# A change to a kernel

A Trainium2 kernel in raw Bass. Each change is traced through the code before it is run; then its result is given, and at the end why.

## The inputs

From the reference program:

~~~python
kernel_name = 'mk_recurrent_d4_jaxref_r8_efa8a8'
~~~

The reference program's inputs, by name, type and shape:

~~~text
L0_attn_x: float32 [2, 512, 256]
L0_attn_w_qkv: float32 [256, 6144]
L0_attn_w_o: float32 [2048, 256]
L0_ffn_gate_w: float32 [256, 8]
L0_ffn_w1: float32 [8, 256, 1024]
L0_ffn_b1: float32 [8, 1024]
L0_ffn_w2: float32 [8, 1024, 256]
L0_ffn_b2: float32 [8, 256]
L0_ffn_wd: float32 [8, 256, 32]
L0_ffn_wu: float32 [8, 32, 256]
L0_ffn_sw1: float32 [256, 1024]
L0_ffn_sb1: float32 [1024]
L0_ffn_sw2: float32 [1024, 256]
L0_ffn_sb2: float32 [256]
L0_ffn_swd: float32 [256, 32]
L0_ffn_swu: float32 [32, 256]
L1_attn_time_first: float32 [256]
L1_attn_time_mix_k: float32 [1, 1, 256]
L1_attn_time_mix_v: float32 [1, 1, 256]
L1_attn_time_mix_r: float32 [1, 1, 256]
L1_attn_xx: float32 [1, 1, 256]
L1_attn_aa: float32 [1, 1, 256]
L1_attn_bb: float32 [1, 1, 256]
L1_attn_pp: float32 [1, 1, 256]
L1_attn_w_key: float32 [256, 256]
L1_attn_w_value: float32 [256, 256]
L1_attn_w_rec: float32 [256, 256]
L1_attn_w_out: float32 [256, 256]
L1_ffn_weight: float32 [256, 256]
L1_ffn_scale_weight: float32 [256]
L1_ffn_bias: float32 [256]
L2_attn_w_qkv: float32 [256, 768]
L2_attn_w_dense: float32 [256, 256]
L2_ffn_Wg: float32 [8, 256, 256]
L2_ffn_Wu: float32 [8, 256, 256]
L2_ffn_Wd: float32 [8, 256, 256]
L2_ffn_Wr: float32 [256, 8]
L2_ffn_temperature: float32 [1]
L3_attn_wq: float32 [256, 256]
L3_attn_wk: float32 [256, 256]
L3_attn_wv: float32 [256, 256]
L3_attn_wo: float32 [256, 256]
L3_attn_lq1: float32 [32]
L3_attn_lk1: float32 [32]
L3_attn_lq2: float32 [32]
L3_attn_lk2: float32 [32]
L3_ffn_W1: float32 [1024, 256]
L3_ffn_W2: float32 [256, 1024]
L3_ffn_W3: float32 [1024, 256]
~~~

## The kernel

This version passes the check below. Parts that the changes do not touch are left out, as marked.

~~~python
from contextlib import ExitStack
import numpy as np
import concourse.bass as bass
from concourse import mybir
F32 = mybir.dt.float32
I32 = mybir.dt.int32
F32R = mybir.dt.float32r
ALU = mybir.AluOpType
ACT = mybir.ActivationFunctionType
AX = mybir.AxisListType
P = 128
B, S, D = 2, 512, 256
T = B * S
NT = T // P
DC = D // P
ST = S // P
LN_EPS = 1e-5
NH, DH = 16, 128
NE, CAP, FF, RANK = 8, 160, 1024, 32
NF = FF // P
SLOTS = 2 * CAP
# ... lines 22 to 32 left out
H3, G3 = 8, 16
# ... lines 34 to 37 left out
def constants():
# ... lines 39 to 53 left out
    c[:, C_SEL:C_SEL + 2] = (i[:, None] // G3) % 2 == np.arange(2)[None, :]
# ... lines 55 to 71 left out
def build(nc, a, out, layers=4):
    ctx = ExitStack()
    with ctx:
        def sem(name):
            return ctx.enter_context(nc.semaphore(name))
        def sb(name, shape, dt=F32):
            return ctx.enter_context(nc.sbuf_tensor(name, shape, dt))
        def twinned(name, shape):
# ... lines 80 to 86 stand in the diff
        s_tok = twinned("s_tok", [P, NT, D])
        g_tok = sb("g_tok", [P, NT, D])
        con = sb("con", [P, C_END])
        ones = sb("ones", [P, P])
        ones_r = sb("ones_r", [P, P])
        stats = sb("stats", [P, NT, 6])
        meanvar = sb("meanvar", [P, NT, 2])
# ... lines 94 to 97 left out
        arenaB = twinned("arenaB", [P, 16384])
        arenaC = twinned("arenaC", [P, 12800])
        arenaD = twinned("arenaD", [P, 2 * (WPACK + 2 * D)])
        small = twinned("small", [P, 1536])
        def part(arena, at, n, **kw):
            v = arena[:, at:at + n]
            return v.rearrange(kw.pop("r"), **kw) if "r" in kw else v
        vals = part(arenaB, 0, NH * T, r="p (h t) -> p h t", h=NH)
        wqkv = [part(arenaC, 768 * q, 768, r="p (c w) -> p c w", c=DC) for q in range(2)]
        wo = part(arenaC, 1536, NH * D, r="p (h d) -> p h d", h=NH)
        qT = [part(arenaC, 5632 + 1024 * q, T) for q in range(2)]
        kT = [part(arenaC, 7680 + 1024 * q, T) for q in range(2)]
        vT = [part(arenaC, 9728 + 1024 * q, T) for q in range(2)]
        acc = [part(arenaC, 11776 + S * b, S) for b in range(B)]
# ... lines 112 to 115 left out
        acc_hi = [part(arenaD, 5632 + S * b, S) for b in range(B)]
# ... lines 117 to 128 left out
        xe = [part(arenaC, 5632 + 768 * q, 768, r="p (s d) -> p s d", s=3) for q in range(2)]
        xeT = [part(arenaC, 640 * q, 640, r="p (c n) -> p c n", c=DC) for q in range(2)]
        hE = part(arenaC, 1280, NF * SLOTS, r="p (f n) -> p f n", f=NF)
        aE = arenaC[0:RANK, 3840:3840 + SLOTS]
        yE = [part(arenaC, 7168 + 768 * q, 768, r="p (s d) -> p s d", s=3) for q in range(2)]
        wexp_hi = [part(arenaC, 8704, 4096), part(arenaB, 0, 4096)]
# ... lines 135 to 137 left out
        hE_hi = part(arenaB, 4096, NF * SLOTS, r="p (f n) -> p f n", f=NF)
        xeT_lo = [part(arenaB, 6656 + 640 * q, 640, r="p (c n) -> p c n", c=DC) for q in range(2)]
        hS = part(arenaB, 0, NF * T, r="p (f t) -> p f t", f=NF)
        sw = part(arenaB, 8192, DC * FF + NF * D + DC * RANK + NF + D)
# ... lines 142 to 145 left out
        hS_hi = [part(arenaD, WPACK + 2 * D, NF * S, r="p (f t) -> p f t", f=NF), part(arenaC, 0, NF * S, r="p (f t) -> p f t", f=NF)]
        sb2 = sw[:, WPACK:WPACK + D]
        swu = arenaB[0:RANK, 12616:12616 + D]
        aS = arenaB[0:RANK, 12872:12872 + T]
        got = [part(arenaC, 8704 + NT * D * k, NT * D, r="p (t d) -> p t d", t=NT) for k in range(2)]
        gate = part(small, 0, DC * NE, r="p (c e) -> p c e", c=DC)
        gate_hi = part(small, 1440, DC * NE, r="p (c e) -> p c e", c=DC)
        lgT = arenaC[0:NE, 0:T]
# ... lines 154 to 157 left out
        before = part(small, 336, 128, r="p (t k e) -> p t k e", t=NT, k=2)
# ... lines 159 to 173 left out
        w_rwkv = part(arenaB, 13896, 4 * DC * D, r="p (i c o) -> p i c o", i=4, c=DC)
        w_lin = part(arenaC, 4160, DC * D, r="p (c o) -> p c o", c=DC)
        lin_scale, lin_bias = part(arenaC, 4672, D), part(arenaC, 4928, D)
        vec = part(small, 756, 16, r="p (i c) -> p i c", i=8)
        offs = part(small, 772, 6, r="p (i c) -> p i c", i=3)
        mixed = part(arenaB, 0, 3 * DC * T, r="p (i c t) -> p i c t", i=3, c=DC)
        kk, vv, rr = (part(arenaB, 6144 + 2048 * i, DC * T, r="p (c t) -> p c t", c=DC) for i in range(3))
        first = part(small, 780, 16, r="p (i c b) -> p i c b", i=4, c=DC)
        w_qkv2 = part(arenaC, 0, DC * (768 + E2), r="p (c n) -> p c n", c=DC)
        w_dense = part(arenaC, 1552, DC * D, r="p (c n) -> p c n", c=DC)
        w_qkv3 = part(arenaC, 2064, DC * 768, r="p (c n) -> p c n", c=DC)
        w_out3 = part(arenaD, 1536, DC * D, r="p (c n) -> p c n", c=DC)
        qkv2 = part(arenaB, 0, NT * 768, r="p (t n) -> p t n", t=NT)
        rot = part(arenaB, 6144, 1024, r="p (t h e) -> p t h e", t=4, h=H2)
        prod = part(arenaB, 7168, 1024, r="p (t h e) -> p t h e", t=4, h=H2)
        ctx_tok = part(arenaB, 8192, NT * D, r="p (t n) -> p t n", t=NT)
        ctxT = part(arenaB, 10240, DC * T, r="p (c t) -> p c t", c=DC)
        tree = part(arenaB, 12288, 1024)
        sc2 = part(arenaB, 13312, 256, r="p (s u m) -> p s u m", s=2, u=2)
        mx2 = part(arenaB, 13568, 128, r="p (s m) -> p s m", s=2)
        wexp2 = [part(arenaD, 1536 * q, 1536, r="p (i c n) -> p i c n", i=3, c=DC) for q in range(2)]
        w_qkv2_hi = part(arenaC, 10752, DC * (768 + E2), r="p (c n) -> p c n", c=DC)
        wexp2_hi = [m.rearrange("p (i c n) -> p i c n", i=3, c=DC)
                    for m in (arenaB[:, 13696:15232], xn[:, 0:6, :].rearrange("p t d -> p (t d)"))]
        gu_hi = [part(arenaC, 6208, DC * T, r="p (f t) -> p f t", f=DC), part(arenaD, 3072, DC * T, r="p (f t) -> p f t", f=DC)]
        gu = [part(arenaC, 8704 + 2048 * q, DC * T, r="p (f t) -> p f t", f=DC) for q in range(2)]
        gs = [part(arenaC, 5184 + 512 * q, S) for q in range(2)]
# ... lines 201 to 204 left out
        xlo3 = part(arenaC, 0, DC * T, r="p (c t) -> p c t", c=DC)
        w_qkv3_hi = part(arenaB, 0, DC * 768, r="p (c n) -> p c n", c=DC)
        w_gate3_hi = part(arenaB, 1536, DC * FF, r="p (c n) -> p c n", c=DC)
        w_up3_hi = part(arenaB, 3584, DC * FF, r="p (c n) -> p c n", c=DC)
        w_gate3 = part(arenaD, 3072, DC * FF, r="p (c n) -> p c n", c=DC)
        w_up3 = part(arenaD, 5120, DC * FF, r="p (c n) -> p c n", c=DC)
        w_down3 = part(arenaD, 7168, NF * D, r="p (f d) -> p f d", f=NF)
# ... lines 212 to 218 stand in the diff
        yT3 = part(arenaC, 0, DC * T, r="p (c t) -> p c t", c=DC)
        q3T = g_tok[:, :, :].rearrange("p a d -> p (a d)").rearrange("p (c t) -> p c t", c=DC)
        kz = [s_tok[:, :, :].rearrange("p a d -> p (a d)").rearrange("p (c t) -> p c t", c=DC),
              part(arenaB, 5632, DC * T, r="p (c t) -> p c t", c=DC)]
        hid3 = part(arenaB, 8192, NF * T, r="p (f t) -> p f t", f=NF)
        sq3 = part(arenaD, 0, 1024, r="p (q n) -> p q n", q=2)
# ... lines 225 to 228 left out
        lam = part(small, 1420, 8)
# ... lines 230 to 232 left out
        rows_d = nc.dram_tensor("rows", (NE * SLOTS, D), F32, kind="Internal").ap()
# ... lines 234 to 283 left out
        gate3_ready, up3_ready, silu3_done, hid3_done = sem("gate3_ready"), sem("up3_ready"), sem("silu3_done"), sem("hid3_done")
        sc3_ready, exp3_done, causal_done, av_ready, norm3_done = sem("sc3_ready"), sem("exp3_done"), sem("causal_done"), sem("av_ready"), sem("norm3_done")
# ... lines 286 to 290 left out
        XLO = [xlo, None, xlo, xlo3]
# ... lines 292 to 295 left out
        HID_BANKS = 4
# ... lines 297 to 300 left out
        block = ctx.enter_context(nc.Block())
        @block.sync
        def _(sp):
# ... lines 304 to 309 left out
            sp.dma_start(lam_in[:, :, :], a["lam"].to_broadcast([P, 128]).rearrange("p (i n) -> p i n", i=4)).then_inc(lam_in_s, 16)
# ... lines 311 to 313 left out
            sp.dma_start(slots_d.rearrange("(p n) d -> p n d", p=P),
                         arenaB[:, 0:NE * SLOTS // P * D].rearrange("p (n d) -> p n d", d=D)).then_inc(slots_zero, 16)
# ... lines 316 to 364 left out
            if layers > 1:
                sp.dma_start(w_rwkv, a["w_rwkv"].rearrange("p (i c o) -> p i c o", i=4, c=DC)).then_inc(w1_in, 16)
                sp.dma_start(part(arenaC, 4160, DC * D), a["w_lin"]).then_inc(wlin_in, 16)
                sp.dma_start(lin_scale, a["lin_scale"].to_broadcast([P, D])).then_inc(wlin_in, 16)
                sp.dma_start(lin_bias, a["lin_bias"].to_broadcast([P, D])).then_inc(wlin_in, 16)
            if layers > 2:
                sp.wait_ge(x_done, NT // 2)
                sp.dma_start(part(arenaD, 7168, NF * D), a["w_down3"]).then_inc(wff3_in, 16)
                sp.dma_start(part(arenaC, 0, 2064), a["w2"]).then_inc(w2_in, 16)
# ... lines 374 to 387 left out
                sp.dma_start(part(arenaC, 2064, 1536), a["w3"][:, 0:1536]).then_inc(w3_in, 16)
# ... lines 389 to 405 left out
        def _(pool):
            pool.memset(mhalf[:, :], -0.5).then_inc(filled, 1)
            pool.memset(ones[:, :], 1.0).then_inc(filled, 1)
            pool.memset(arenaB[:, 0:NE * SLOTS // P * D], 0.0).then_inc(filled, 1)
# ... lines 410 to 417 left out
            def rotary_attention():
                def heads(s0, which):
                    return qkv2[:, 4 * s0:4 * s0 + 4, which * D:(which + 1) * D]
                def table(at, half=None):
                    v = con[:, at:at + D]
# ... lines 423 to 429 left out
                for which in range(2):
                    v = heads(1, which)
# ... lines 432 to 434 left out
                    link(pool.tensor_tensor(v, v, r3, ALU.add))
                link(pool.memset(sc2[:, 0, 1, :], 4.0 * BLOCKED))
                for s0, u0 in ((0, 0), (1, 0), (1, 1)):
                    link(pool.tensor_tensor(p3, heads(s0, 0), heads(u0, 1), ALU.mult))
                    src = p3.rearrange("p t (h e) -> p (t h) e", h=H2)
                    for lv, w in enumerate((8, 4, 2, 1)):
# ... lines 441 to 443 left out
                        link(pool.tensor_tensor(dst, src[:, :, 0:w], src[:, :, w:2 * w], ALU.add))
# ... lines 445 to 447 left out
                for s0 in range(2):
# ... lines 449 to 452 left out
                    pool.tensor_tensor(ctx_tok[:, 4 * s0:4 * s0 + 4, :], r3, p3, ALU.add).then_inc(ctx_done, 1)
# ... lines 454 to 456 left out
            def split_qkv(h, q, turn):
                pool.wait_ge(wqkv_in[q], 16 * turn + 16)
                pool.tensor_tensor(r(wqkv_hi[q]), wqkv[q], ones[:, 0:1].unsqueeze(1).to_broadcast([P, DC, 3 * DH]), ALU.mult
# ... lines 460 to 462 left out
            def rest_k(h, q, b):
                sl = slice(b * S, (b + 1) * S)
                pool.wait_ge(kfull_done, 2 * h + b + 1)
                pool.tensor_tensor(r(klo[q][:, sl]), klo[q][:, sl], rounded(kT[q][:, sl]), ALU.subtract).then_inc(klo_done, 1)
            def split_sums(h, b):
                pool.wait_ge(acc_done, ACC0 + 8 * h + 4 * b + 4)
                pool.tensor_tensor(r(acc_hi[b]), acc[b], ones[:, 0:1].to_broadcast([P, S]), ALU.mult).then_inc(acc_rounded, 1)
                pool.wait_ge(acc_rounded, 2 * h + b + 1)
                pool.tensor_tensor(r(acc[b]), acc[b], rounded(acc_hi[b]), ALU.subtract).then_inc(acc_split, 1)
            def head(h, q, turn, first=False):
# ... lines 473 to 483 left out
            head(0, 0, 1, first=True)
            with pool.Fori(0, NH // 2 - 2) as pair:
                head(2 * pair + 1, 1, pair + 1)
                head(2 * pair + 2, 0, pair + 2)
            head(NH - 3, 1, NH // 2 - 1)
# ... lines 489 to 521 left out
            def split_flat(n, v, hi):
                pool.tensor_tensor(r(hi), v, ones[:, 0:1].to_broadcast([P, v.shape[1]]), ALU.mult).then_inc(wq_rounded, 1)
                pool.wait_ge(wq_rounded, n)
                pool.tensor_tensor(r(v), v, rounded(hi), ALU.subtract).then_inc(wq_split, 1)
            if layers > 2:
                pool.wait_ge(w2_in, 16)
                split_flat(1, part(arenaC, 0, DC * (768 + E2)), part(arenaC, 10752, DC * (768 + E2)))
                pool.wait_ge(had_copied, 4)
                for stage, (src, dst) in enumerate([(had_b, w_down3), (w_down3, had_b), (had_b, w_down3)]):
                    step = 1 << stage
                    v = [m.rearrange("p (u two w) d -> p u two (w d)", two=2, w=step) for m in (src, dst)]
                    pool.tensor_tensor(v[1][:, :, 0], v[0][:, :, 0], v[0][:, :, 1], ALU.add).then_inc(had_done, 1)
# ... lines 534 to 537 left out
            if layers > 3:
                pool.wait_ge(w3_in, 32)
                split_flat(2, part(arenaC, 2064, DC * 768), part(arenaB, 0, DC * 768))
                for i in (1, 0):
                    if i == 0:
                        rsqrt(3)
                    for n in range(2):
                        pool.wait_ge(ff3_rounded, 4 * (1 - i) + 2 * n + 2)
                        v, h = part(arenaD, 3072 + 2048 * i + 1024 * n, 1024), part(arenaB, 1536 + 2048 * i + 1024 * n, 1024)
                        pool.tensor_tensor(r(v), v, rounded(h), ALU.subtract).then_inc(ff3_split, 1)
                for t in range(NT):
                    pool.wait_ge(qkv_done, 2 * NT + 2 * t + 2)
                    if t >= 2:
                        pool.wait_ge(ms_done, t - 1)
                    pool.tensor_tensor(sq3[:, t % 2, :], qk3[:, t, :], qk3[:, t, :], ALU.mult).then_inc(sq_done, 1)
                pool.wait_ge(rms_done, 1)
# ... lines 554 to 562 stand in the diff
        def _(pe):
            def turn_xn(layer):
                pe.wait_ge(con_in, 16)
                for t in range(NT):
                    pe.wait_ge(xn_done, NT * layer + t + 1)
                    for c in range(DC):
                        o = bank[t // 2][:, (t % 2) * 256 + c * P:(t % 2) * 256 + (c + 1) * P]
                        mm = pe.transpose(o, xn[:, t, c * P:(c + 1) * P], ident)
                    mm.then_inc(turn_ready, 1)
# ... lines 572 to 577 left out
            def logits_rows():
                pe.wait_ge(gate_split, 1)
                for b in range(B):
                    for c in range(DC):
                        lhs, rhs = [m[:, c, :] for m in (gate_hi, gate)], [m[:, c, b * S:(b + 1) * S] for m in (xnT, xlo)]
                        product(pe, bank[b][0:NE, :], lhs, rhs, c == 0, False)
                        mm = pe.matmul(bank[b][0:NE, :], r(lhs[1]), r(rhs[1]), start=False, stop=c == DC - 1)
                    mm.then_inc(lgT_ready, 1)
            def logits_turn():
                pe.wait_ge(lgT_done, 2)
                for t in range(NT):
                    mm = pe.transpose(bank[2][:, t * NE:(t + 1) * NE], lgT[:, t * P:(t + 1) * P], ident[0:NE, 0:NE])
                mm.then_inc(logits_ready, 1)
            def places():
                pe.wait_ge(oh_done, 1)
                pe.matmul(bank[7][:, 0:128], con[:, C_TRI:C_TRI + P], oh.rearrange("p t k e -> p (t k e)"), start=True, stop=False)
                pe.matmul(bank[7][:, 0:128], ones[:, :], before.rearrange("p t k e -> p (t k e)"), start=False, stop=True
                          ).then_inc(place_ready, 1)
            PROJ = [(0, 0), (1, 0), (0, 1), (1, 1), (2, 0), (2, 1)]
            def project_tile(h, q, n, first=False):
# ... lines 598 to 604 left out
                for c in range(DC):
                    mm = product(pe, bank[n % 3][:, :], [m[q][:, c, w * DH:(w + 1) * DH] for m in (wqkv_hi, wqkv)],
                                 [m[:, c, b * S:(b + 1) * S] for m in (xnT, xlo)], c == 0, c == DC - 1)
                mm.then_inc(proj_ready, 1)
            def score(h, q, n):
                b = n // ST
                if n % ST == 0:
# ... lines 612 to 616 left out
            def colsum(h, b, whole=False):
                pe.wait_ge(vals_done, 2 * h + b + 1)
                if whole:
                    pe.wait_ge(acc_done, ACC0 + 8 * h + 4 * b + 4)
                    pe.matmul(bank[7][:, :], ones[:, :], acc[b], start=True, stop=True).then_inc(colsum_ready, 1)
# ... lines 622 to 625 left out
            def head(h, q, first=False, last=False):
# ... lines 627 to 647 left out
            head(0, 0, first=True)
            with pe.Fori(0, NH // 2 - 1) as pair:
                head(2 * pair + 1, 1)
                head(2 * pair + 2, 0)
            head(NH - 1, 1, last=True)
# ... lines 653 to 655 left out
            for t in range(NT):
# ... lines 657 to 660 left out
                for h in range(NH):
# ... lines 662 to 664 left out
                    mm = pe.matmul(bank[t // 2][:, (t % 2) * D:(t % 2 + 1) * D], vals[:, h, t * P:(t + 1) * P], wo[:, h, :],
                                   start=(h == 0), stop=(h == NH - 1))
                mm.then_inc(s_ready, 1)
            pe.wait_ge(s_done, NT // 2)
            def turn(e, pair, q):
                pe.wait_ge(xe_in[q], 32 * pair + 32)
                pe.wait_ge(xeT_done, 2 * e + 2)
                for c in range(DC):
                    for s, rows in enumerate(SROWS):
                        mm = pe.transpose(bank[c][:, s * P:s * P + rows], xe[q][0:rows, s, c * P:(c + 1) * P],
                                          ident[0:rows, 0:rows])
                    mm.then_inc(xeT_ready, 1)
            def hidden(e, q):
                pe.wait_ge(w_split, 4 * e + 2)
                pe.wait_ge(xeT_done, TURN0 + 2 * e + 2)
                for n in range(NF + 1):
# ... lines 681 to 685 left out
                    for c in range(DC):
                        w = [m[q][:, c, f * P:(f + 1) * P] if n else v[q][:, c, :] for m, v in ((w1_hi, wd_hi), (w1, wd))]
                        mm = product(pe, bank[2 + n % HID_BANKS][0:P if n else RANK, 0:SLOTS], w,
                                     [m[q][:, c, :] for m in (xeT, xeT_lo)], c == 0, c == DC - 1)
                    mm.then_inc(hid_ready, 1)
            def rows_of(e, turn, q):
                pe.wait_ge(w2exp0_in[q], 48 * turn + 48)
                for s, rows in enumerate(SROWS):
# ... lines 694 to 703 left out
                    mm = pe.matmul(o, aE[:, s * P:s * P + rows], wu[q], start=False, stop=True)
                    if s:
                        mm.then_inc(y_ready, 1)
# ... lines 707 to 719 left out
            for b in range(B):
                for f in range(NF + 1):
# ... lines 722 to 724 left out
                    for c in range(DC):
                        w = [m[:, c, f * P:(f + 1) * P] if f < NF else v[:, c, :] for m, v in ((sw1_hi, swd_hi), (sw1, swd))]
                        mm = product(pe, bank[n % 4][0:P if f < NF else RANK, :], w, [m[:, c, b * S:(b + 1) * S] for m in (xnT, xlo)],
                                     c == 0, c == DC - 1)
                    mm.then_inc(shid_ready, 1)
            pe.wait_ge(shid_done, B * (NF + 1))
# ... lines 731 to 733 left out
            for t in range(NT):
                b = t // ST
                o = bank[4 + t // 2][:, (t % 2) * D:(t % 2 + 1) * D]
                for f in range(NF):
                    if t % ST == 0:
                        pe.wait_ge(hS_split, NF * b + f + 1)
                    product(pe, o, [hS_hi[b][:, f, t % ST * P:(t % ST + 1) * P], hS[:, f, t * P:(t + 1) * P]],
                            [m[:, f, :] for m in (sw2_hi, sw2)], f == 0, False)
                pe.matmul(o, aS[:, t * P:(t + 1) * P], swu, start=False, stop=True).then_inc(sh_ready, 1)
            def token_major(lhs, w, first_bank, free, ready):
                for t in range(NT):
                    if free and t % 2 == 0:
                        free(t // 2)
                    for c in range(DC):
                        mm = pe.matmul(bank[first_bank + t // 2][:, (t % 2) * D:(t % 2 + 1) * D], lhs[:, c, t * P:(t + 1) * P],
                                       w[:, c, :], start=(c == 0), stop=(c == DC - 1))
                    mm.then_inc(ready, 1)
            def qkv_rows(w, w_hi, layer):
                for t in range(NT):
# ... lines 753 to 758 left out
                    for o, w0, n in ((bank[b0][:, :], 0, 512), (bank[b0 + 1][:, 0:n1], 512, n1)):
                        for c in range(DC):
                            mm = product(pe, o, [m[:, c, t * P:(t + 1) * P] for m in (xnT, XLO[layer])],
                                         [m[:, c, w0:w0 + n] for m in (w_hi, w)], c == 0, c == DC - 1)
                    mm.then_inc(qkv_ready, 1)
            if layers > 1:
# ... lines 765 to 767 left out
                for i in (0, 2, 1):
                    for b in range(B):
                        pe.wait_ge(mix_done, B * (0, 2, 1)[i] + b + 1)
                        for o in range(DC):
                            if n >= 4:
                                pe.wait_ge(kr_done, n - 3)
                            for c in range(DC):
                                mm = pe.matmul(bank[4 + n % 4][:, :], w_rwkv[:, i, c, o * P:(o + 1) * P],
                                               mixed[:, i, c, b * S:(b + 1) * S], start=(c == 0), stop=(c == DC - 1))
                            mm.then_inc(kvr_ready, 1)
# ... lines 778 to 789 left out
            if layers > 2:
# ... lines 791 to 794 left out
                def gate_up(e, q):
                    pe.wait_ge(gateup_split, e + 1)
                    for n in range(4):
                        f, b = n // 2, n % 2
                        for i, (rdy, done) in enumerate(((gate_ready, silu2_done), (up_ready, gu_done))):
                            pe.wait_ge(done, 4 * e + n + 1)
                            for c in range(DC):
                                mm = product(pe, bank[2 * i + n % 2][:, :], [m[q][:, i, c, f * P:(f + 1) * P] for m in (wexp2_hi, wexp2)],
                                             [m[:, c, b * S:(b + 1) * S] for m in (xnT, xlo)], c == 0, c == DC - 1)
                            mm.then_inc(rdy, 1)
                def down(e, q):
                    pe.wait_ge(gu_split, 4 * e + 4)
                    pe.wait_ge(down_split, e + 1)
                    for t in range(NT):
                        if t % 2 == 0:
                            pe.wait_ge(e2_done, 8 * e + t + 2)
                        for f in range(DC):
                            mm = product(pe, bank[4 + t // 2][:, (t % 2) * D:(t % 2 + 1) * D], [m[q][:, f, t * P:(t + 1) * P] for m in (gu_hi, gu)],
                                         [m[q][:, 2, f, :] for m in (wexp2_hi, wexp2)], f == 0, f == DC - 1)
                        mm.then_inc(e2_ready, 1)
# ... lines 815 to 823 left out
                for t in range(NT):
                    for c in range(DC):
                        mm = pe.transpose(bank[t // 2][:, (t % 2) * 256 + c * P:(t % 2) * 256 + (c + 1) * P],
                                          ctx_tok[:, t, c * P:(c + 1) * P], ident)
                    mm.then_inc(ctxT_ready, 1)
# ... lines 829 to 831 left out
            if layers > 3:
# ... lines 833 to 836 left out
                def turn_qk(t):
# ... lines 838 to 841 left out
                    for j in range(4):
                        mm = pe.transpose(bank[4 + t % 4][:, j * P:(j + 1) * P], qk3[:, t, j * P:(j + 1) * P], ident)
                    mm.then_inc(qkT_ready, 1)
                pe.wait_ge(ff3_split, 4)
                for n in range(2 * NF):
                    f, b = n // 2, n % 2
                    for i, (w, rdy, done) in enumerate((((w_gate3_hi, w_gate3), gate3_ready, silu3_done),
# ... lines 849 to 851 left out
                        for c in range(DC):
                            mm = product(pe, bank[2 * i + n % 2][:, :], [m[:, c, f * P:(f + 1) * P] for m in w],
                                         [m[:, c, b * S:(b + 1) * S] for m in (xnT, xlo3)], c == 0, c == DC - 1)
                        mm.then_inc(rdy, 1)
                    if n >= 6 and n % 2 == 0 and (n - 6) // 2 < 5:
                        turn_qk((n - 6) // 2)
                for t in range(5, NT):
                    turn_qk(t)
                pe.wait_ge(qT_done, NT)
# ... lines 861 to 894 stand in the diff
                        mm = pe.matmul(bank[t // 2][:, (t % 2) * D:(t % 2 + 1) * D], hid3[:, f, t * P:(t + 1) * P], w_down3[:, f, :],
# ... lines 896 to 902 stand in the diff
            link = Link(dve, dve_link)
            dve.sem_inc(vals_done, VALS0)
            dve.sem_inc(y_done, Y0)
            dve.sem_inc(acc_done, ACC0)
            def residual(layer, i):
                sl = slice(2 * i, 2 * i + 2)
                pair = [m[:, sl, :].rearrange("p a d -> p (a d)") for m in (x, s_tok, g_tok)]
# ... lines 910 to 922 left out
                dve.tensor_tensor(pair[0], pair[0], g, ALU.add).then_inc(x_done, 1)
                dve.wait_ge(x_done, NT // 2 * layer + i + 1)
            def statistics(layer, i):
# ... lines 926 to 931 left out
                sl = slice(2 * i, 2 * i + 2)
                dve.tensor_scalar(veps[:, sl], meanvar[:, sl, 1], LN_EPS, None, ALU.add).then_inc(ln_var, 1)
# ... lines 934 to 958 left out
            def rest_q(h, q, b):
                dve.wait_ge(q_done, 2 * h + b + 1)
                sl = slice(b * S, (b + 1) * S)
                dve.scalar_tensor_tensor(r(qlo[q][:, sl]), bank[2 if b else 0][:, :], DH ** -0.5, rounded(qT[q][:, sl]),
                                         ALU.mult, ALU.subtract).then_inc(qlo_done, 1)
            for b in range(B):
# ... lines 965 to 969 left out
            def invert(h, n):
                dve.wait_ge(exp_done, EXP0 + 8 * h + n + 1)
                dve.reciprocal(rowinv[:, n % 4:n % 4 + 1], rowsum[:, n % 4:n % 4 + 1]).then_inc(inv_done, 1)
            def accumulate(h, n):
                inv = rowinv[:, n % 4:n % 4 + 1]
                dve.wait_ge(inv_done, 8 * h + n + 1)
                if n % ST == 0:
                    ins = dve.tensor_scalar(acc[n // ST], prob[n % 4], inv, None, ALU.mult)
                else:
                    dve.wait_ge(acc_done, ACC0 + 8 * h + n)
                    ins = dve.scalar_tensor_tensor(acc[n // ST], prob[n % 4], inv, acc[n // ST], ALU.mult, ALU.add)
# ... lines 981 to 987 left out
            def head(h, q, first=False, last=False):
# ... lines 989 to 1004 left out
            head(0, 0, first=True)
            with dve.Fori(0, NH // 2 - 1) as pair:
                head(2 * pair + 1, 1)
                head(2 * pair + 2, 0)
            head(NH - 1, 1, last=True)
# ... lines 1010 to 1026 left out
            link(dve.scalar_tensor_tensor(lg, oh[:, :, 0, :], OUT_OF_REACH, lg, ALU.mult, ALU.add))
# ... lines 1028 to 1030 left out
            for t in range(1, NT):
                if t == 1:
                    link(dve.tensor_copy(before[:, 1, :, :], oh[:, 0, :, :]))
                else:
                    link(dve.tensor_tensor(before[:, t, :, :], before[:, t - 1, :, :], oh[:, t - 1, :, :], ALU.add))
# ... lines 1036 to 1045 left out
            dve.tensor_scalar(put_at[:, :, :], slot, NO_SLOT, None, ALU.add).then_inc(at_done, 1)
            link(dve.tensor_scalar(pos, pos, CAP - 1.0, None, ALU.min))
            dve.tensor_tensor(get_at[:, :, :], base, pos, ALU.add).then_inc(at_done, 1)
# ... lines 1049 to 1061 left out
            def expert(e, q, pair, last=False):
# ... lines 1063 to 1074 left out
                dve.tensor_tensor(yE[q][:, 0:2, :], bank[6][:, :].rearrange("p (s d) -> p s d", s=2),
                                  b2[q].unsqueeze(1).to_broadcast([P, 2, D]), ALU.add).then_inc(y_done, 1)
                dve.wait_ge(y_ready, 2 * e + 2)
                dve.tensor_tensor(yE[q][0:SROWS[2], 2, :], y_bank(2), b2[q][0:SROWS[2], :], ALU.add).then_inc(y_done, 1)
# ... lines 1079 to 1100 left out
            for i in range(NT // 2):
                dve.wait_ge(sh_ready, 2 * i + 2)
                dve.scalar_tensor_tensor(s_tok[:, 2 * i:2 * i + 2, :], bank[4 + i][:, :].rearrange("p (t d) -> p t d", t=2), 0.2,
                                         got[0][:, 2 * i:2 * i + 2, :], ALU.mult, ALU.add).then_inc(ffn_done, 1)
# ... lines 1105 to 1147 left out
            if layers > 1:
# ... lines 1149 to 1173 left out
                for b in range(B):
# ... lines 1175 to 1181 left out
                    link(dve.tensor_tensor(f[3], f[3], kk[:, :, b * S:b * S + 1], ALU.add))
                    link(dve.reciprocal(mixed[:, 0, :, sl], kk[:, :, sl]))
                    dve.reciprocal(mixed[:, 0, :, b * S:b * S + 1], f[3]).then_inc(inv1_done, 1)
                for b in range(B):
                    sl = slice(b * S, (b + 1) * S)
# ... lines 1187 to 1191 left out
                    link(dve.tensor_tensor(n0, n0, first[:, 2, :, b:b + 1], ALU.add))
# ... lines 1193 to 1196 left out
                for i in range(NT // 2):
                    dve.wait_ge(g_ready, 2 * i + 2)
                    dve.tensor_tensor(g_tok[:, 2 * i:2 * i + 2, :], bank[i][:, :].rearrange("p (t d) -> p t d", t=2),
                                      lin_bias.unsqueeze(1).to_broadcast([P, 2, D]), ALU.add).then_inc(ffn_done, 1)
                between(1)
            if layers > 2:
# ... lines 1203 to 1230 left out
                def add_expert(e, q, last=False):
                    for t in range(NT):
                        dve.wait_ge(e2_ready, 8 * e + 2 * (t // 2) + 2)
                        w = gw[:, t, e:e + 1] if isinstance(e, int) else gw[:, t, bass.ds(e, 1)]
                        dve.scalar_tensor_tensor(g_tok[:, t, :], bank[4 + t // 2][:, (t % 2) * D:(t % 2 + 1) * D], w,
                                                 g_tok[:, t, :], ALU.mult, ALU.add).then_inc(e2_done, 1)
# ... lines 1237 to 1259 left out
                def divide():
                    dve.wait_ge(sexp_done, 1)
                    link(dve.tensor_tensor(mx2, sc2[:, :, 0, :], sc2[:, :, 1, :], ALU.add))
                    link(dve.reciprocal(mx2, mx2))
# ... lines 1264 to 1277 left out
            if layers > 3:
                dve.wait_ge(lam_in_s, 16)
                for i in range(2):
                    link(dve.tensor_tensor(lam_in[:, 2 * i, :], lam_in[:, 2 * i, :], lam_in[:, 2 * i + 1, :], ALU.mult))
                    dve.tensor_reduce(lam[:, i:i + 1], lam_in[:, 2 * i, :], AX.X, ALU.add).then_inc(lam_sum, 1)
                dve.wait_ge(lam_exp, 1)
                link(dve.tensor_tensor(lam[:, 2:3], lam[:, 1:2], lam[:, 0:1], ALU.subtract))
                link(dve.tensor_scalar(lam[:, 2:3], lam[:, 2:3], LAMBDA_INIT, None, ALU.subtract))
                mean, root = (m[:, :, :].rearrange("p t g -> p (t g)") for m in (rms, rmsr))
                def newton():
# ... lines 1288 to 1290 left out
                    link(dve.tensor_scalar(step3, step3, -0.5, 1.5, ALU.mult, ALU.add))
                    dve.tensor_tensor(root, root, step3, ALU.mult).then_inc(rms_done, 1)
                def keys3(t):
                    dve.wait_ge(qT_done, t + 1)
                    dve.wait_ge(qkT_ready, t + 1)
                    for j in range(2):
                        dve.tensor_scalar(kz[j][:, :, t * P:(t + 1) * P], bank[4 + t % 4][:, 256:512].rearrange("p (c n) -> p c n", c=DC),
                                          con[:, C_SEL + j:C_SEL + j + 1], None, ALU.mult).then_inc(kz_done, 1)
                for t in range(NT):
                    dve.wait_ge(sq_done, t + 1)
                    dve.tensor_reduce(rms[:, t, :], sq3[:, t % 2, :].rearrange("p (g e) -> p g e", e=G3), AX.X, ALU.add).then_inc(ms_done, 1)
                dve.wait_ge(ms_done, NT)
                link(dve.tensor_scalar(mean, mean, 1.0 / G3, RMS_EPS, ALU.mult, ALU.add))
                dve.reciprocal(root, mean).then_inc(inverse_done, 1)
                for n in range(2 * NF):
                    f, b = n // 2, n % 2
                    dve.wait_ge(up3_ready, n + 1)
                    dve.wait_ge(silu3_done, n + 1)
                    dve.tensor_tensor(hid3[:, f, b * S:(b + 1) * S], bank[2 + n % 2][:, :], gs3[n % 2], ALU.mult).then_inc(hid3_done, 1)
                    if n == 1:
                        newton()
                    if n >= 7 and n % 2 == 1 and (n - 7) // 2 < 5:
# ... lines 1313 to 1334 stand in the diff
                                      ).then_inc(ffn_done, 1)
                between(3)
        @block.scalar
        def _(act):
            act.sem_inc(exp_done, EXP0)
            act.sem_inc(xeT_done, TURN0)
            def turned(layer):
# ... lines 1342 to 1355 left out
            def exponent(h, n):
                r = n % 4
                act.wait_ge(max_done, 8 * h + n + 1)
                act.activation(prob[r], prob[r], ACT.Exp, bias=negmax[:, r:r + 1],
                               accum_out=rowsum[:, r:r + 1]).then_inc(exp_done, 1)
            def head(h, q, first=False, last=False):
# ... lines 1362 to 1377 left out
            act.copy(ones_r[:, :].bitcast(F32R), ones[:, :]).then_inc(ones_rounded, 1)
            for b in range(B):
# ... lines 1380 to 1385 left out
            head(0, 0, first=True)
            with act.Fori(0, NH // 2 - 1) as pair:
                head(2 * pair + 1, 1)
                head(2 * pair + 2, 0)
            head(NH - 1, 1, last=True)
            act.wait_ge(lg_shift, 1)
            act.activation(ex, ex, ACT.Exp).then_inc(ex_done, 1)
            act.wait_ge(lg_shift, 2)
            act.activation(gap, gap, ACT.Exp).then_inc(ex_done, 1)
# ... lines 1395 to 1439 left out
            for b in range(B):
# ... lines 1441 to 1457 left out
            if layers > 1:
                turned(1)
                act.wait_ge(vec_in, 32)
                def act_exponentials():
                    for b in range(B):
                        act.wait_ge(low_done, b + 1)
                        act.activation(kk[:, :, b * S:(b + 1) * S], kk[:, :, b * S:(b + 1) * S], ACT.Exp).then_inc(e_done, 1)
                        act.activation(first[:, 1, :, b:b + 1], first[:, 1, :, b:b + 1], ACT.Exp).then_inc(e_done, 1)
                for i in (0, 2):
                    if i:
                        act_exponentials()
                    for b in range(B):
# ... lines 1470 to 1483 left out
            def qkv_copy(layer, first=0, end=NT):
                for t in range(first, end):
                    act.wait_ge(qkv_ready, NT * (layer - 2) + t + 1)
                    b0 = QKV_BANK[t % 3]
                    qk, v = (qkv2[:, t, 0:512], qkv2[:, t, 512:768]) if layer == 2 else (qk3[:, t, :], v3[:, t, :])
# ... lines 1489 to 1492 left out
            if layers > 2:
# ... lines 1494 to 1505 left out
                act.activation(gw, dist, ACT.Exp, scale=-1.0 / 0.1).then_inc(gexp_done, 1)
                act.activation(fb, dist, ACT.Exp, scale=-1.0 / 0.3).then_inc(gexp_done, 1)
# ... lines 1508 to 1529 left out
                act.activation(sc2, sc2, ACT.Exp).then_inc(sexp_done, 1)
# ... lines 1531 to 1536 left out
                if layers > 3:
                    act.wait_ge(w3_in, 32)
                    act.wait_ge(ctx_done, 2)
                    for n in range(4):
                        act.copy(r(part(arenaB, 3584 + 512 * n, 512)), part(arenaD, 5120 + 512 * n, 512)).then_inc(ff3_rounded, 1)
# ... lines 1542 to 1546 left out
            if layers > 3:
                turned(3)
                act.wait_ge(wgate3_in, 16)
                for n in range(4):
                    act.copy(r(part(arenaB, 1536 + 512 * n, 512)), part(arenaD, 3072 + 512 * n, 512)).then_inc(ff3_rounded, 1)
                act.wait_ge(lam_sum, 2)
                act.activation(lam[:, 0:2], lam[:, 0:2], ACT.Exp).then_inc(lam_exp, 1)
                qkv_copy(3)
                def queries3(t):
                    act.wait_ge(qkT_ready, t + 1)
                    act.copy(q3T[:, :, t * P:(t + 1) * P], bank[4 + t % 4][:, 0:256].rearrange("p (c n) -> p c n", c=DC)
                             ).then_inc(qT_done, 1)
                for n in range(2 * NF):
                    act.wait_ge(gate3_ready, n + 1)
                    if n >= 2:
                        act.wait_ge(hid3_done, n - 1)
                    act.activation(gs3[n % 2], bank[n % 2][:, :], ACT.Silu).then_inc(silu3_done, 1)
                    if n == 1:
                        act.wait_ge(inverse_done, 1)
                        act.activation(rmsr[:, :, :], rmsr[:, :, :], ACT.Sqrt).then_inc(root_done, 1)
                    if n >= 7 and n % 2 == 1 and (n - 7) // 2 < 5:
# ... lines 1568 to 1580 stand in the diff
    return np.ascontiguousarray(w.reshape(k // P, P, n).transpose(1, 0, 2).reshape(P, -1))
def layout(i):
    f = {k: np.asarray(v) for k, v in i.items()}
    w = f["L0_attn_w_qkv"].reshape(DC, P, 3, NH, DH).transpose(3, 1, 0, 2, 4)
    d = {
        "x": f["L0_attn_x"].reshape(T, D),
        "con": constants(),
# ... lines 1588 to 1605 left out
        "lam": np.concatenate([f[f"L3_attn_{k}"] for k in ("lq1", "lk1", "lq2", "lk2")]).reshape(1, 128),
# ... lines 1607 to 1616 left out
def kernel(**inputs):
# ... lines 1618 to 1627 left out
    return r.results[0]["out_x"].reshape(B, S, D)
~~~

## The check

Each version is built for the chip and then run in the instruction-level simulator with its race detector on. The run must end, and the outputs must be finite and agree with the reference within bounds. A version can fail by a data race, a semaphore race, a deadlock, NaN or inf, wrong values, a read of memory that it has not written, or a refusal by the build. The simulator fills memory that was never written with NaN and refuses most reads of bytes that still belong to an earlier tile.

## Change 1, to the kernel above

~~~diff
--- before.py
+++ after.py
@@ -80,7 +80,8 @@
             with nc.sbuf_tensor(name + "_rounded", shape, F32) as second:
                 TWIN[name] = second
             return sb(name, shape)
-        bank = [ctx.enter_context(nc.psum_tensor(f"bank{i}", [P, 512], F32)) for i in range(8)]
+        pairs = [ctx.enter_context(nc.psum_tensor(f"banks{i}", [P, 1024], F32)) for i in range(4)]
+        bank = [pairs[i // 2][:, 512 * (i % 2):512 * (i % 2) + 512] for i in range(8)]
         x = sb("x", [P, NT, D])
         xn = twinned("xn", [P, NT, D])
         xnT = twinned("xnT", [P, DC, T])
@@ -212,7 +213,14 @@
         had_b = part(arenaC, 6208, NF * D, r="p (f d) -> p f d", f=NF)
         qk3 = part(arenaC, 4096, NT * 512, r="p (t n) -> p t n", t=NT)
         v3 = part(arenaC, 8192, NT * D, r="p (t n) -> p t n", t=NT)
-        prob3 = part(arenaC, 4096, 4096, r="p (q h n) -> p q h n", q=2, h=4)
+        prob3 = [part(a, at + 1024 * q, 1024, r="p (h n) -> p h n", h=4) for a, at in ((arenaC, 4096), (arenaB, 0)) for q in range(4)]
+        UNITS3 = [(g, h, kt) for g in range(8) for h in range(2) for kt in range(2 * h + 2)]
+        LAG3 = 3
+        DIAGONAL3 = [n for n, (g, h, kt) in enumerate(UNITS3) if kt >= 2 * h]
+        GROUPS3 = [[u for u, v in enumerate(UNITS3) if v[0:2] == (m // 2, m % 2)] for m in range(16)]
+        def queries_of(u):
+            g, h, kt = UNITS3[u]
+            return max(256 * h, P * kt), 256 * (h + 1)
         y3 = part(arenaC, 10240, 1024, r="p (i n) -> p i n", i=2)
         zinv = part(arenaC, 11264, 512)
         gs3 = [part(arenaC, 11776 + 512 * q, S) for q in range(2)]
@@ -554,9 +562,9 @@
                 for t in range(NT):
                     v = qk3[:, t, :].rearrange("p (g e) -> p g e", e=G3)
                     pool.tensor_tensor(v, v, rmsr[:, t, :].unsqueeze(2).to_broadcast([P, 32, G3]), ALU.mult).then_inc(qk_done, 1)
-                for u in range(32):
-                    pool.wait_ge(exp3_done, 4 * u + 4)
-                    d = prob3[:, u % 2, :, 0:P]
+                for u in DIAGONAL3:
+                    pool.wait_ge(exp3_done, 2 * u + 2)
+                    d = prob3[u % 8][:, :, 0:P]
                     pool.tensor_tensor(d, d, con[:, C_CAUSAL:C_CAUSAL + P].unsqueeze(1).to_broadcast([P, 4, P]), ALU.mult
                                        ).then_inc(causal_done, 1)
         @block.tensor
@@ -861,34 +869,48 @@
                 pe.wait_ge(kz_done, 2 * NT)
                 pe.wait_ge(silu3_done, 2 * NF)
                 pe.wait_ge(hid3_done, 2 * NF)
-                def unit(u):
-                    return u // 16, u // 8 % 2, u // 4 % 2, u % 4
                 def scores3(u):
-                    b, c, j, kt = unit(u)
+                    g, h, kt = UNITS3[u]
+                    b, c, j = g // 4, g // 2 % 2, g % 2
+                    q0, q1 = queries_of(u)
+                    if u:
+                        pe.wait_ge(exp3_done, 2 * u - 1)
                     for hh in range(4):
                         rows = slice(32 * hh, 32 * hh + 32)
-                        if u:
-                            pe.wait_ge(exp3_done, 4 * u - 3 + hh)
-                        pe.matmul(bank[hh][:, 0:S - kt * P], kz[j][rows, c, b * S + kt * P:b * S + (kt + 1) * P],
-                                  q3T[rows, c, b * S + kt * P:(b + 1) * S], start=True, stop=True,
-                                  tile_position=(32 * hh, 0)).then_inc(sc3_ready, 1)
-                def mix3(u):
-                    b, c, j, kt = unit(u)
-                    pe.wait_ge(causal_done, u + 1)
-                    if kt == 0 and u >= 8:
-                        pe.wait_ge(norm3_done, u // 4 - 1)
-                    for o, which in ((bank[4 + j], 0), (bank[6 + j], 1)):
-                        for hh in range(4):
-                            head = 4 * c + hh
-                            w = ones[:, 0:32] if which else v3[:, ST * b + kt, 32 * head:32 * head + 32]
-                            mm = pe.matmul(o[32 * hh:32 * hh + 32, kt * P:S], w, prob3[:, u % 2, hh, 0:S - kt * P],
-                                           start=(kt == 0), stop=(kt == ST - 1), tile_position=(0, 32 * hh))
-                    mm.then_inc(av_ready, 1)
-                scores3(0)
-                for u in range(32):
-                    if u < 31:
-                        scores3(u + 1)
-                    mix3(u)
+                        mm = pe.matmul(pairs[(2 * u + hh // 2) % 3][:, 512 * (hh % 2):512 * (hh % 2) + q1 - q0],
+                                       kz[j][rows, c, b * S + kt * P:b * S + (kt + 1) * P],
+                                       q3T[rows, c, b * S + q0:b * S + q1], start=True, stop=True, tile_position=(32 * hh, 0))
+                        mm.then_inc(sc3_ready, 1)
+                def mix3(m, u, which):
+                    g, h, kt = UNITS3[u]
+                    b, c = g // 4, g // 2 % 2
+                    q0, q1 = queries_of(u)
+                    for hh in range(4):
+                        head = 4 * c + hh
+                        w = ones[:, 0:32] if which else v3[:, ST * b + kt, 32 * head:32 * head + 32]
+                        mm = pe.matmul(bank[6 + m % 2][32 * hh:32 * hh + 32, 256 * which + q0 - 256 * h:256 * which + 256],
+                                       w, prob3[u % 8][:, hh, 0:q1 - q0],
+                                       start=(kt == 0), stop=(kt == 2 * h + 1), tile_position=(0, 32 * hh))
+                    return mm
+                def values3(u):
+                    g, h, kt = UNITS3[u]
+                    m = 2 * g + h
+                    if u in DIAGONAL3:
+                        pe.wait_ge(causal_done, DIAGONAL3.index(u) + 1)
+                    else:
+                        pe.wait_ge(exp3_done, 2 * u + 2)
+                    if kt == 0 and m >= 2:
+                        pe.wait_ge(norm3_done, m - 1)
+                    mix3(m, u, 0)
+                    if u == GROUPS3[m][-1]:
+                        for v in GROUPS3[m]:
+                            mm = mix3(m, v, 1)
+                        mm.then_inc(av_ready, 1)
+                for u in range(len(UNITS3) + LAG3):
+                    if u < len(UNITS3):
+                        scores3(u)
+                    if u >= LAG3:
+                        values3(u - LAG3)
                 pe.wait_ge(had_done, 6)
                 for t in range(NT):
                     for f in range(NF):
@@ -896,7 +918,7 @@
                                        start=(f == 0), stop=(f == NF - 1))
                     mm.then_inc(g3_ready, 1)
                 pe.wait_ge(wout3_in, 16)
-                pe.wait_ge(norm3_done, 8)
+                pe.wait_ge(norm3_done, 16)
                 token_major(yT3, w_out3, 4, None, s_ready)
         @block.vector
         def _(dve):
@@ -1313,22 +1335,23 @@
                         keys3((n - 7) // 2)
                 for t in range(5, NT):
                     keys3(t)
-                def normalise(b, c, j):
-                    i = 4 * b + 2 * c + j
-                    dve.wait_ge(av_ready, 4 * i + 4)
-                    if i:
-                        dve.wait_ge(norm3_done, i)
-                    link(dve.reciprocal(zinv, bank[6 + j][:, :]))
+                def normalise(g, h):
+                    b, c, j, m = g // 4, g // 2 % 2, g % 2, 2 * g + h
+                    o = bank[6 + m % 2]
+                    part_of = slice(256 * h, 256 * h + 256)
+                    dve.wait_ge(av_ready, m + 1)
+                    if m:
+                        dve.wait_ge(norm3_done, m)
+                    link(dve.reciprocal(zinv[:, 0:256], o[:, 256:512]))
                     if j == 0:
-                        dve.tensor_tensor(y3[:, 0, :], bank[4][:, :], zinv, ALU.mult).then_inc(norm3_done, 1)
+                        dve.tensor_tensor(y3[:, 0, part_of], o[:, 0:256], zinv[:, 0:256], ALU.mult).then_inc(norm3_done, 1)
                     else:
-                        link(dve.tensor_tensor(y3[:, 1, :], bank[5][:, :], zinv, ALU.mult))
-                        dve.scalar_tensor_tensor(yT3[:, c, b * S:(b + 1) * S], y3[:, 1, :], lam[:, 2:3], y3[:, 0, :],
-                                                 ALU.mult, ALU.add).then_inc(norm3_done, 1)
-                for b in range(B):
-                    for c in range(DC):
-                        normalise(b, c, 0)
-                        normalise(b, c, 1)
+                        link(dve.tensor_tensor(y3[:, 1, part_of], o[:, 0:256], zinv[:, 0:256], ALU.mult))
+                        dve.scalar_tensor_tensor(yT3[:, c, b * S + 256 * h:b * S + 256 * h + 256], y3[:, 1, part_of], lam[:, 2:3],
+                                                 y3[:, 0, part_of], ALU.mult, ALU.add).then_inc(norm3_done, 1)
+                for g in range(8):
+                    for h in range(2):
+                        normalise(g, h)
                 for i in range(NT // 2):
                     dve.wait_ge(g3_ready, 2 * i + 2)
                     dve.tensor_scalar(g_tok[:, 2 * i:2 * i + 2, :].rearrange("p a d -> p (a d)"), bank[i][:, :], FF ** -0.5, None, ALU.mult
@@ -1568,13 +1591,15 @@
                         queries3((n - 7) // 2)
                 for t in range(5, NT):
                     queries3(t)
-                for u in range(32):
-                    w = S - u % 4 * P
-                    for hh in range(4):
-                        act.wait_ge(sc3_ready, 4 * u + hh + 1)
-                        if u >= 2 and hh == 0:
-                            act.wait_ge(av_ready, u - 1)
-                        act.activation(prob3[:, u % 2, hh, 0:w], bank[hh][:, 0:w], ACT.Exp, scale=G3 ** -0.5).then_inc(exp3_done, 1)
+                for u in range(len(UNITS3)):
+                    q0, q1 = queries_of(u)
+                    if u >= 8:
+                        act.wait_ge(av_ready, [m for m, units in enumerate(GROUPS3) if u - 8 in units][0] + 1)
+                    for i in range(2):
+                        act.wait_ge(sc3_ready, 4 * u + 2 * i + 2)
+                        v = pairs[(2 * u + i) % 3][:, :].rearrange("p (h n) -> p h n", h=2)
+                        act.activation(prob3[u % 8][:, 2 * i:2 * i + 2, 0:q1 - q0], v[:, :, 0:q1 - q0], ACT.Exp, scale=G3 ** -0.5
+                                       ).then_inc(exp3_done, 1)
                 gate_silu(3)
 def _rows(w):
     k, n = w.shape
~~~

### Trace

1. Hunks in order.
   - `bank[i]` becomes a 512-column view of four `[P, 1024]` PSUM tensors `pairs`.
   - `prob3` becomes eight 1024-column slots: 0-3 at arenaC 4096..8192, 4-7 at arenaB 0..4096. Tables `UNITS3`, `DIAGONAL3`, `GROUPS3` and `queries_of` are new.
   - Pool masks only diagonal units, waiting on `exp3_done` and raising `causal_done`.
   - PE: scores go to pairs 0-2, values and sums to banks 6/7, with lag 3. It touches `sc3_ready`, `exp3_done`, `causal_done`, `norm3_done` and `av_ready`.
   - The final PE wait changes from `norm3_done` 8 to 16.
   - DVE: `normalise(g, h)` works on half the queries and touches `zinv`, `y3` and `yT3`.
   - ACT: one exponential covers two heads over two banks.

2. Tables. Each g gives kt 0,1 for h=0 and kt 0..3 for h=1: 6 units, 48 in all. `queries_of` gives [0,256), [128,256), then [256,512) three times and [384,512). Diagonal means kt >= 2h: kt 0,1 at h=0 and kt 2,3 at h=1. Their q0 is 0, 128, 256, 384, equal to 128·kt, so columns `0:P` are the diagonal block. kt 0,1 at h=1 lie wholly below the diagonal and need no mask. `DIAGONAL3` holds 32 entries. `v[0:2] == (m // 2, m % 2)` matches (g, h), so m = 2g+h throughout. In the `prob3` comprehension the loop name `a` is local and leaves the input dictionary alone.

3. PSUM space and operands. Four tensors of 4 KiB fill exactly 16 KiB per partition, as eight 2 KiB banks did. Does any matmul cross a bank? A score output starts at 512·(hh%2) and is at most 256 wide; a mix output ends at column 512 of bank 6 or 7. Neither crosses. The ACT read `v[:, :, 0:q1 - q0]` is [128, 2, 256] with step 512 over two banks; the Trainium skill, "Advanced Engine Details and Errata", says trn2 lets one instruction read several PSUM banks. Input and output shapes agree, and the output is SBUF. Printed uses of `bank[i]` all index it again, which a view supports as the `part` views do. The body of `y_bank` is left out.

4. Score banks. Does PE overwrite a pair before ACT has read it? Use s = 2u+i occupies pair s%3, last used by s-3.
   - u=1: s=2 takes pair 2 for the first time, s=3 takes pair 0, read by exp number 0, needing `exp3_done` 1. The wait `2 * u - 1` is 1.
   - u=2: s=4,5 need exps 1 and 2, so 3; the wait is 3.
   - u=47: s=94,95 need exps 91 and 92, so 93; the wait is 93.
   
   The count is exact. Before unit 0, banks 0-3 held gate/up results, closed by `silu3_done` and `hid3_done` at 16; banks 4-7 held transposes, closed by `qT_done` NT and `kz_done` 2·NT.

5. Row tiles. Could two row tiles write one bank together? hh=0 and 1 write the two banks of one pair, hh=2 and 3 those of the next. The third pair goes to the following unit's first half; its second half reuses this unit's first pair only behind the step 4 wait. The hazard stated in the Trainium skill's "PSUM — Partial Sum Buffer" is therefore absent. ACT waits `4 * u + 2 * i + 2`: 2 and 4 at u=0, 190 and 192 at u=47, against four increments a unit.

6. Values and sums share a bank. Does a start erase something live? For m=1 (units 2..5), values take columns 0:256 with start at kt=0; kt=3 adds to 128:256. Only after the last value matmul, at `u == GROUPS3[m][-1]`, do the sums start in 256:512. Their start clears bits over the bank × quadrant, not data, and no later value matmul of that group needs the bits. The next group's values go to the other bank. The kt=0 sum covers all of 256:512, so the reciprocal reads written data. The four column tiles write different quadrants of one bank.

7. Reusing banks 6/7. Group m uses 6+m%2. For m=2 PE waits `norm3_done` 1, which is group 0; for m=15 it waits 14, which is group 13. Each `normalise` call raises it once, on its last PSUM-consuming chain: for j=0 the multiply itself, for j=1 a linked multiply followed by the incrementing instruction. The final 16 matches 8·2 calls.

8. Slot reuse. The sums reread every slot of the group, so slots must live until `av_ready`. Unit 8 writes slot 0 and waits for group 0, count 1. Unit 10 replaces unit 2 of group 1 and waits 2. Unit 47 replaces unit 39: g=6, h=1, group 13, wait 14. `av_ready` rises once per group on the last sum matmul, and matmuls complete in program order, so all earlier reads are covered. Pool's mask on the old slot precedes PE's reads through `causal_done`.

9. Masks. Pool waits `2 * u + 2`, both exps of that unit. PE waits `DIAGONAL3.index(u) + 1`: unit 0 gives 1, unit 4 gives 3, unit 47 gives 32. Units such as 2 and 3 wait directly on `exp3_done` 6 and 8. Every read is ordered behind its writer.

10. Could lag 3 and eight slots close a cycle? `scores3(u)` needs an exp of unit u-1, which needs the group holding u-9. That group ends at most at u-6, while PE has already issued `values3(u-4)`. At u=12: exp of 11 needs group 1 (unit 3), ending at unit 5; values through 8 are issued. `values3(8)` needs exp of 8 and `norm3_done` only for earlier groups. At the tail, units 45..47 need exps whose scores are issued. No cycle exists.

11. New memory at arenaB 0..4096. It overlaps `w_qkv3_hi`, `w_gate3_hi` and the first 512 columns of `w_up3_hi`, ending before `kz[1]` at 5632 and `hid3` at 8192. The first write is unit 4, after `sc3_ready` 18; the scores follow every gate/up matmul on PE. Pool's reads of the same hi copies precede them through `pe.wait_ge(ff3_split, 4)`. Pool's QKV split read sits ahead of its gate/up splits, so the same count lies after it. Slots 0-3 overlay `qk3`, whose last transposes also precede unit 0. Prob slots are read as plain F32, with no rounded view involved.

12. DVE buffers. `zinv` is reused after the wait for `norm3_done` m. Order is g0h0, g0h1, g1h0, g1h1, so both halves of `y3[:, 0]` exist before g=1 reads them, and g=2 overwrites them only after counted increments. The odd call writes `yT3` at the matching 256-column half; g//4 and g//2%2 reproduce the old b and c. Reciprocal and multiply each take one PSUM tensor input.

13. After the loop, PE writes banks 0-3 for `hid3`. `values3(47)` waits for the 32nd mask, which waited for `exp3_done` 96, so every ACT read of pairs 0-2 has finished. Banks 4-7 wait for `norm3_done` 16 as well. Omitted lines could hold other waits on the renumbered semaphores; none is printed.

14. Weighing. No printed line leaves a fault. The riskiest new access is ACT's exponential of unit 4 into arenaB, closed by `act.wait_ge(sc3_ready, 4 * u + 2 * i + 2)` behind PE's earlier waits; next is slot reuse, closed by the `av_ready` group lookup. What remains is the two-bank tensor at the builder and unseen users of `bank`. The forecast is a pass.

Verdict before the run: it passes the check (chance of passing: 88 in 100).

### Result

The version passed the check. It also gave the right result on a Trainium2 chip.

## Why change 1 passed

A near version failed with a data race:

~~~text
PsumBankConflict: PSUM bank conflict (core 0): PE WRITE(banks0) and the earlier PE WRITE(banks0) both use PSUM bank 0, partitions 0-31, and nothing orders them: the earlier instruction is PE instruction #3905 and engine PE is only synchronized with PE instructions through #3904. PSUM collision: two Tensor Engine matmuls from different row tiles (stationary operands at SBUF partitions 0 and 32, tiling mode 32x128) write the same PSUM bank quadrant (partitions 0-127 and 0-127) without ordering. The PE array runs different row tiles of one tiling mode concurrently; on trn2 this is NRT error 1004 (PSUM_COLLISION) at 4 or more fp32 columns per matmul and silently wrong sums at 1-2 columns.
[cut]
~~~

From that version to this one (the hunks that bear on the fault; 3 others are left out):

~~~diff
--- before.py
+++ after.py
@@ -872,35 +874,42 @@
                     b, c, j = g // 4, g // 2 % 2, g % 2
                     q0, q1 = queries_of(u)
-                    if u >= 3:
-                        pe.wait_ge(exp3_done, u - 2)
+                    if u:
+                        pe.wait_ge(exp3_done, 2 * u - 1)
                     for hh in range(4):
                         rows = slice(32 * hh, 32 * hh + 32)
-                        mm = pe.matmul(pairs[u % 3][:, 256 * hh:256 * hh + q1 - q0], kz[j][rows, c, b * S + kt * P:b * S + (kt + 1) * P],
+                        mm = pe.matmul(pairs[(2 * u + hh // 2) % 3][:, 512 * (hh % 2):512 * (hh % 2) + q1 - q0],
+                                       kz[j][rows, c, b * S + kt * P:b * S + (kt + 1) * P],
                                        q3T[rows, c, b * S + q0:b * S + q1], start=True, stop=True, tile_position=(32 * hh, 0))
-                    mm.then_inc(sc3_ready, 1)
-                def mix3(u):
+                        mm.then_inc(sc3_ready, 1)
+                def mix3(m, u, which):
                     g, h, kt = UNITS3[u]
-                    b, c, m = g // 4, g // 2 % 2, 2 * g + h
+                    b, c = g // 4, g // 2 % 2
                     q0, q1 = queries_of(u)
+                    for hh in range(4):
+                        head = 4 * c + hh
+                        w = ones[:, 0:32] if which else v3[:, ST * b + kt, 32 * head:32 * head + 32]
+                        mm = pe.matmul(bank[6 + m % 2][32 * hh:32 * hh + 32, 256 * which + q0 - 256 * h:256 * which + 256],
+                                       w, prob3[u % 8][:, hh, 0:q1 - q0],
+                                       start=(kt == 0), stop=(kt == 2 * h + 1), tile_position=(0, 32 * hh))
+                    return mm
+                def values3(u):
+                    g, h, kt = UNITS3[u]
+                    m = 2 * g + h
                     if u in DIAGONAL3:
                         pe.wait_ge(causal_done, DIAGONAL3.index(u) + 1)
                     else:
-                        pe.wait_ge(exp3_done, u + 1)
+                        pe.wait_ge(exp3_done, 2 * u + 2)
                     if kt == 0 and m >= 2:
                         pe.wait_ge(norm3_done, m - 1)
-                    for which in range(2):
-                        for hh in range(4):
-                            head = 4 * c + hh
-                            w = ones[:, 0:32] if which else v3[:, ST * b + kt, 32 * head:32 * head + 32]
-                            mm = pe.matmul(bank[6 + m % 2][32 * hh:32 * hh + 32, 256 * which + q0 - 256 * h:256 * which + 256],
-                                           w, prob3[:, u % 4, hh, 0:q1 - q0],
-                                           start=(kt == 0 and which == 0), stop=(kt == 2 * h + 1), tile_position=(0, 32 * hh))
-                    mm.then_inc(av_ready, 1)
-                scores3(0)
-                scores3(1)
-                for u in range(len(UNITS3)):
-                    if u + 2 < len(UNITS3):
-                        scores3(u + 2)
-                    mix3(u)
+                    mix3(m, u, 0)
+                    if u == GROUPS3[m][-1]:
+                        for v in GROUPS3[m]:
+                            mm = mix3(m, v, 1)
+                        mm.then_inc(av_ready, 1)
+                for u in range(len(UNITS3) + LAG3):
+                    if u < len(UNITS3):
+                        scores3(u)
+                    if u >= LAG3:
+                        values3(u - LAG3)
                 pe.wait_ge(had_done, 6)
                 for t in range(NT):
@@ -1585,9 +1594,11 @@
                 for u in range(len(UNITS3)):
                     q0, q1 = queries_of(u)
-                    act.wait_ge(sc3_ready, u + 1)
-                    if u >= 4:
-                        act.wait_ge(av_ready, u - 3)
-                    act.activation(prob3[:, u % 4, :, 0:q1 - q0], pairs[u % 3][:, :].rearrange("p (h n) -> p h n", h=4)[:, :, 0:q1 - q0],
-                                   ACT.Exp, scale=G3 ** -0.5).then_inc(exp3_done, 1)
+                    if u >= 8:
+                        act.wait_ge(av_ready, [m for m, units in enumerate(GROUPS3) if u - 8 in units][0] + 1)
+                    for i in range(2):
+                        act.wait_ge(sc3_ready, 4 * u + 2 * i + 2)
+                        v = pairs[(2 * u + i) % 3][:, :].rearrange("p (h n) -> p h n", h=2)
+                        act.activation(prob3[u % 8][:, 2 * i:2 * i + 2, 0:q1 - q0], v[:, :, 0:q1 - q0], ACT.Exp, scale=G3 ** -0.5
+                                       ).then_inc(exp3_done, 1)
                 gate_silu(3)
 def _rows(w):
~~~

The easiest place to break is the score matmuls. The four heads sit at `rows = slice(32 * hh, 32 * hh + 32)`, so they are four row tiles, which the PE array can run concurrently.

The line that keeps them apart is `pairs[(2 * u + hh // 2) % 3][:, 512 * (hh % 2):512 * (hh % 2) + q1 - q0]`. Heads 0 and 1 get the two banks of one pair, heads 2 and 3 those of the next. Reuse by another row tile waits for `exp3_done` at `2 * u - 1`. Unit 1's heads 2 and 3 return to pair 0 only after exponential 0 has read it.

The near version wrote `pairs[u % 3][:, 256 * hh:256 * hh + q1 - q0]`. Heads 0 and 1 then share the pair's first bank, heads 2 and 3 its second. The message reports this: stationary operands at partitions 0 and 32, both writing bank 0 of `banks0`. The earlier write is PE #3905, and PE is synchronized with its own instructions only through #3904. Disjoint columns do not help. The message states the rule, and the Trainium skill's PSUM page agrees: different row tiles may not write one bank and quadrant together. The starting kernel was protected by `bank[hh]`, one bank per head.

Longer slot life is covered by the `av_ready` group lookup in front of each reuse.

The trace in hindsight. The forecast was right. Step 5 decided it: it asked whether two row tiles share a bank and closed this with the pair layout and step 4's wait. That is exactly the near version's fault. The recount agrees: 48 units, 32 diagonal; waits 1, 3 and 93 for units 1, 2 and 47; `av_ready` 14 for unit 47; `exp3_done` 96 behind the last mask. Step 3 has one slip: a mix output ends at column 512 only for the sums (`which` = 1), and the values end at column 256. Its conclusion that neither crosses a bank holds. Steps 3, 13 and 14 left doubts over the two-bank tensor, unseen uses of `bank` and omitted waits; the simulator pass settles them for the checker, and the correct chip run shows no harm there.

To carry over. When small-K matmuls at different 32-row positions are repacked in PSUM, map each to its bank, not just its columns. Check that no two row tiles of one tiling mode share a bank and quadrant without a wait or an explicit drain between them, including when a later unit reuses the bank.
